# Token-norm Gram matrix rebuilt from centred values and a reciprocal variance, off the log/exp path

A Trainium2 kernel in raw Bass, reviewed for correctness before it was run.

## The reference

~~~python
import numpy as np
import jax
import jax.numpy as jnp
def _softmax(x, axis=-1):
    return jax.nn.softmax(x, axis=axis)
def _gelu(x):
    return jax.nn.gelu(x, approximate=True)
def _silu(x):
    return jax.nn.silu(x)
def _sigmoid(x):
    return jax.nn.sigmoid(x)
def _layernorm(x, axis=-1, eps=1e-05):
    m = jnp.mean(x, axis=axis, keepdims=True)
    v = jnp.var(x, axis=axis, keepdims=True)
    return (x - m) / jnp.sqrt(v + eps)
def _scatter_add(tgt, idx, src, axis=0):
    return tgt.at[idx].add(src)
def _segment_sum(src, seg, n):
    return jax.ops.segment_sum(src, seg, n)
kernel_name = 'mk_conv_attn_hybrid_d2_conv_nchw128_r4_dfda26'
def setup_inputs(seed: int=0):
    np.random.seed(seed)
    _w = jnp.asarray
    def _rec_inputs():
        import jax
        import jax.numpy as jnp
        _gk = jax.random.key(seed)
        x = -0.0005207 + 1.001 * jax.random.normal(jax.random.fold_in(_gk, 1), (4, 32, 16, 16), jnp.float32)
        return x
    x = _rec_inputs()
    def _L0_conv_setup():
        import jax, jax.numpy as jnp
        import numpy as np
        EPS = 1e-05
        def instance_norm(x, gamma, beta):
            mu = jnp.mean(x, axis=(2, 3), keepdims=True)
            var = jnp.var(x, axis=(2, 3), keepdims=True)
            xh = (x - mu) * jax.lax.rsqrt(var + EPS)
            return xh * gamma[None, :, None, None] + beta[None, :, None, None]
        def conv1x1(x, w, b):
            return jnp.einsum('bchw,oc->bohw', x, w) + b[None, :, None, None]
        key = jax.random.key(seed)
        ks = jax.random.split(key, 16)
        B, C, H, W = (4, 32, 16, 16)
        s = 1.0 / np.sqrt(C)
        inp = {'x': jax.random.normal(ks[0], (B, C, H, W), jnp.float32), 'in_gamma': jnp.ones((C,), jnp.float32), 'in_beta': jnp.zeros((C,), jnp.float32), 'wq': jax.random.uniform(ks[1], (C, C), jnp.float32, -s, s), 'bq': jax.random.uniform(ks[2], (C,), jnp.float32, -s, s), 'wk': jax.random.uniform(ks[3], (C, C), jnp.float32, -s, s), 'bk': jax.random.uniform(ks[4], (C,), jnp.float32, -s, s), 'wv': jax.random.uniform(ks[5], (C, C), jnp.float32, -s, s), 'bv': jax.random.uniform(ks[6], (C,), jnp.float32, -s, s), 'wo': jax.random.uniform(ks[7], (C, C), jnp.float32, -s, s), 'bo': jax.random.uniform(ks[8], (C,), jnp.float32, -s, s), 'w_cbr': jax.random.uniform(ks[9], (C, C), jnp.float32, -s, s), 'b_cbr': jax.random.uniform(ks[10], (C,), jnp.float32, -s, s), 'g_cbr': jnp.ones((C,), jnp.float32), 'be_cbr': jnp.zeros((C,), jnp.float32)}
        return inp
    _L0_conv_all = _L0_conv_setup()
    _L0_conv_in = {k: v for k, v in _L0_conv_all.items() if k in ('in_gamma', 'in_beta', 'wq', 'bq', 'wk', 'bk', 'wv', 'bv', 'wo', 'bo', 'w_cbr', 'b_cbr', 'g_cbr', 'be_cbr')}
    del _L0_conv_all
    def _L1_attn_setup():
        import jax, jax.numpy as jnp
        import numpy as np
        key = jax.random.key(seed)
        x = jax.random.normal(key, (4, 1024, 32), dtype=jnp.float32)
        return {'x': x}
    _L1_attn_all = _L1_attn_setup()
    _L1_attn_in = {k: v for k, v in _L1_attn_all.items() if k in ()}
    del _L1_attn_all
    def _L1_ffn_setup():
        import jax, jax.numpy as jnp
        import numpy as np
        B, S, D, E, H, O, K = (128, 512, 32, 16, 128, 32, 8)
        key = jax.random.key(seed)
        k0, k1, k2, k3 = jax.random.split(key, 4)
        x = jax.random.normal(k0, (B, S, D), dtype=jnp.float32)
        gate_w = jax.random.normal(k1, (E, D), dtype=jnp.float32) * (1.0 / np.sqrt(D))
        gate_b = jnp.zeros((E,), dtype=jnp.float32)
        weight1 = jax.random.uniform(k2, (E, D + 1, H), dtype=jnp.float32, minval=-1.0, maxval=1.0) * (1.0 / np.sqrt(D + 1))
        weight2 = jax.random.uniform(k3, (E, H + 1, O), dtype=jnp.float32, minval=-1.0, maxval=1.0) * (1.0 / np.sqrt(H + 1))
        return {'x': x, 'gate_w': gate_w, 'gate_b': gate_b, 'weight1': weight1, 'weight2': weight2}
    _L1_ffn_all = _L1_ffn_setup()
    _L1_ffn_in = {k: v for k, v in _L1_ffn_all.items() if k in ('gate_w', 'gate_b', 'weight1', 'weight2')}
    del _L1_ffn_all
    return {'x': x, 'L0_conv_in_gamma': _L0_conv_in['in_gamma'], 'L0_conv_in_beta': _L0_conv_in['in_beta'], 'L0_conv_wq': _L0_conv_in['wq'], 'L0_conv_bq': _L0_conv_in['bq'], 'L0_conv_wk': _L0_conv_in['wk'], 'L0_conv_bk': _L0_conv_in['bk'], 'L0_conv_wv': _L0_conv_in['wv'], 'L0_conv_bv': _L0_conv_in['bv'], 'L0_conv_wo': _L0_conv_in['wo'], 'L0_conv_bo': _L0_conv_in['bo'], 'L0_conv_w_cbr': _L0_conv_in['w_cbr'], 'L0_conv_b_cbr': _L0_conv_in['b_cbr'], 'L0_conv_g_cbr': _L0_conv_in['g_cbr'], 'L0_conv_be_cbr': _L0_conv_in['be_cbr'], 'L1_ffn_gate_w': _L1_ffn_in['gate_w'], 'L1_ffn_gate_b': _L1_ffn_in['gate_b'], 'L1_ffn_weight1': _L1_ffn_in['weight1'], 'L1_ffn_weight2': _L1_ffn_in['weight2']}
def reference(x, L0_conv_in_gamma, L0_conv_in_beta, L0_conv_wq, L0_conv_bq, L0_conv_wk, L0_conv_bk, L0_conv_wv, L0_conv_bv, L0_conv_wo, L0_conv_bo, L0_conv_w_cbr, L0_conv_b_cbr, L0_conv_g_cbr, L0_conv_be_cbr, L1_ffn_gate_w, L1_ffn_gate_b, L1_ffn_weight1, L1_ffn_weight2):
    import jax
    import jax.numpy as jnp
    def _L0_conv_ref(x, in_gamma, in_beta, wq, bq, wk, bk, wv, bv, wo, bo, w_cbr, b_cbr, g_cbr, be_cbr):
        import jax, jax.numpy as jnp
        import numpy as np
        EPS = 1e-05
        def instance_norm(x, gamma, beta):
            mu = jnp.mean(x, axis=(2, 3), keepdims=True)
            var = jnp.var(x, axis=(2, 3), keepdims=True)
            xh = (x - mu) * jax.lax.rsqrt(var + EPS)
            return xh * gamma[None, :, None, None] + beta[None, :, None, None]
        def conv1x1(x, w, b):
            return jnp.einsum('bchw,oc->bohw', x, w) + b[None, :, None, None]
        B, C, H, W = x.shape
        x_norm = instance_norm(x, in_gamma, in_beta)
        q = conv1x1(x_norm, wq, bq)
        k = conv1x1(x_norm, wk, bk)
        v = conv1x1(x_norm, wv, bv)
        N = H * W
        q = q.reshape(B, C, N).transpose(0, 2, 1)
        k = k.reshape(B, C, N)
        v = v.reshape(B, C, N).transpose(0, 2, 1)
        attn = jnp.einsum('bnc,bcm->bnm', q, k) * C ** (-0.5)
        attn = jax.nn.softmax(attn, axis=-1)
        o = jnp.einsum('bnm,bmc->bnc', attn, v)
        o = o.transpose(0, 2, 1).reshape(B, C, H, W)
        o = conv1x1(o, wo, bo)
        o = o + x
        cbr = jax.nn.relu(instance_norm(conv1x1(o, w_cbr, b_cbr), g_cbr, be_cbr))
        return o + cbr
    def _L1_attn_ref(x):
        import jax, jax.numpy as jnp
        import numpy as np
        scores = jnp.einsum('btd,bsd->bts', x, x)
        out = jnp.einsum('bts,bsd->btd', scores, x)
        return out
    def _L1_ffn_ref(x, gate_w, gate_b, weight1, weight2):
        import jax, jax.numpy as jnp
        import numpy as np
        B, S, D, E, H, O, K = (128, 512, 32, 16, 128, 32, 8)
        Bn, Sn, Dn = x.shape
        logits = jnp.einsum('bsd,ed->bse', x, gate_w) + gate_b
        probs = jax.nn.softmax(logits, axis=1)
        vals, idx = jax.lax.top_k(probs.transpose(0, 2, 1), K)
        topv = vals.transpose(0, 2, 1)
        topi = idx.transpose(0, 2, 1)
        flat_idx = topi.reshape(Bn, K * E)
        gathered = jnp.take_along_axis(x, flat_idx[:, :, None], axis=1)
        gathered = gathered.reshape(Bn, K, E, Dn)
        pooled = jnp.einsum('bked,bke->bed', gathered, topv)
        ones = jnp.ones((E, Bn, 1), dtype=x.dtype)
        h = jnp.concatenate([pooled.transpose(1, 0, 2), ones], axis=-1)
        h = jax.nn.gelu(jnp.einsum('ebd,edh->ebh', h, weight1), approximate=False)
        h = jnp.concatenate([h, ones], axis=-1)
        out = jnp.einsum('ebh,eho->ebo', h, weight2)
        out = out.transpose(1, 0, 2)
        weighted = jnp.einsum('beo,bke->bkeo', out, topv).reshape(Bn, K * E, O)
        outputs = jnp.zeros((Bn, Sn, O), dtype=x.dtype)
        outputs = outputs.at[jnp.arange(Bn)[:, None], flat_idx].add(weighted)
        return outputs
    def _gn(v, G=32, eps=1e-05):
        B_, C_, H_, W_ = v.shape
        g = v.reshape(B_, G, C_ // G, H_, W_)
        m = jnp.mean(g, axis=(2, 3, 4), keepdims=True)
        s = jnp.var(g, axis=(2, 3, 4), keepdims=True)
        return ((g - m) / jnp.sqrt(s + eps)).reshape(v.shape)
    def _ln_c(v, eps=1e-06):
        m = jnp.mean(v, axis=1, keepdims=True)
        s = jnp.var(v, axis=1, keepdims=True)
        return (v - m) / jnp.sqrt(s + eps)
    def _ln_t(v, eps=1e-05):
        m = jnp.mean(v, axis=-1, keepdims=True)
        s = jnp.var(v, axis=-1, keepdims=True)
        return (v - m) / jnp.sqrt(s + eps)
    def _to_tokens(v):
        B_, C_, H_, W_ = v.shape
        return v.reshape(B_, C_, H_ * W_).transpose(0, 2, 1)
    def _from_tokens(t, like):
        B_, C_, H_, W_ = like.shape
        return t.transpose(0, 2, 1).reshape(B_, C_, H_, W_)
    x = _L0_conv_ref(x, L0_conv_in_gamma, L0_conv_in_beta, L0_conv_wq, L0_conv_bq, L0_conv_wk, L0_conv_bk, L0_conv_wv, L0_conv_bv, L0_conv_wo, L0_conv_bo, L0_conv_w_cbr, L0_conv_b_cbr, L0_conv_g_cbr, L0_conv_be_cbr)
    t = _to_tokens(x)
    t = t + _L1_attn_ref(_ln_t(t))
    t = t + _L1_ffn_ref(_ln_t(t), L1_ffn_gate_w, L1_ffn_gate_b, L1_ffn_weight1, L1_ffn_weight2)
    x = _from_tokens(t, x)
    return x
_drawn_inputs = setup_inputs
def setup_inputs(seed=0):
    import zlib
    import numpy as np
    out = dict(_drawn_inputs(seed))
    spreads = {'L0_conv_in_gamma': (1.0, 0.6),
     'L0_conv_in_beta': (0.0, 0.1),
     'L0_conv_g_cbr': (1.0, 0.2),
     'L0_conv_be_cbr': (0.0, 0.1),
     'L1_ffn_gate_b': (0.0, 0.8)}
    factors = {'L0_conv_bq': 8.0,
     'L0_conv_bk': 64.0,
     'L0_conv_b_cbr': 64.0,
     'L1_ffn_gate_w': 64.0,
     'L1_ffn_weight1': 64.0,
     'L1_ffn_weight2': 64.0}
    for name, (base, spread) in spreads.items():
        noise = np.random.default_rng([zlib.crc32(name.encode()), seed]).standard_normal(out[name].shape)
        drawn = base * np.exp(spread * noise) if base else spread * noise
        out[name] = jnp.asarray(drawn.astype(out[name].dtype))
    for name, factor in factors.items():
        out[name] = (out[name] * factor).astype(out[name].dtype)
    return out
~~~

## The kernel before

This version passed the check below.

~~~python
from contextlib import ExitStack
import numpy as np
import concourse.bass as bass
from concourse import mybir
F32 = mybir.dt.float32
ALU = mybir.AluOpType
ACT = mybir.ActivationFunctionType
AX = mybir.AxisListType
B, C, N = 4, 32, 256
P = B * C
J = N // P
E, H, K = 16, 128, 8
EP = 32
GE = P // C
NG = E // GE
EPS = 1e-5
TAKEN = -3.0e38
WARM = [14, 0, 6, 4, 0, 0, 6, 8, 4, 2, 1, 6, 0]
VEC = ["in_gamma", "in_beta", "bq", "bk", "bv", "bo", "g_cbr", "be_cbr", "gate_b"]
MAT = ["wv", "woT", "wcT"]
CON = ["ident", "center", "mean", "block", "gateT"]
def hybrid_block(nc, xv, wqk, mats, bcb, cons, masks, w1, w2, rows, out):
    with ExitStack() as ctx:
        def sb(name, shape):
            return ctx.enter_context(nc.sbuf_tensor(name, shape, F32))
        names = """x_in wqk_in wvo_in ident_in cons_in masks_in w1_in w2_in rows_in bcbr_in out_done
            eps_set ysq_eps hdiag_zero qm_zero
            stats agg lnv rstd xcen_ready xn_ready
            prod1_mm vmat0_mm prod1_ready vmat0_ready prod2_mm prod2_ready bias1_mm bias1_ready xres_ready
            q_mm k_mm q_ready k_ready v_mm vu_ready vo_ready
            s_mm max_ready exp_ready pt_mm pt_dve pt_act pv_mm pv0_mm rsum_ready
            onu_ready ono_ready u_mm o_mm ustats uagg lnu urstd ucen_ready uaff urelu y_ready
            yc_mm ysq_ready yvar_ready lny yrstd_ready xt_ready g_mm g_ready xc_mm xc_ready
            tc_mm tsq_ready tcs_ready var_mm raw_mm lnt trstd_ready logits_ready
            x2c_ready x2t_mm x2t_ready top_ready negmax_ready gexp_ready gsum_ready taken_ready
            wm_ready grec_ready wt_mm wt_dve wt_act pool_mm rep_ready rept_mm pool_ready h_mm h_ready
            z_mm place_ready zsel_ready zsum_ready z_ready f_mm final_dve final_act"""
        s = {n: ctx.enter_context(nc.semaphore(n)) for n in names.split()}
        ps = ctx.enter_context(nc.psum_tensor("ps", [P, 8, 512], F32))
        xvec = sb("xvec", [P, N + len(VEC)])
        xs = xvec[:, 0:N]
        qkv = sb("qkv", [P, 2, P])
        mat = sb("mat", [P, len(MAT), P])
        con = sb("con", [P, len(CON), P])
        v = {n: xvec[:, N + i:N + i + 1] for i, n in enumerate(VEC)}
        m = {n: mat[:, i, :] for i, n in enumerate(MAT)} | {"wqT": qkv[:, 0, :], "wkT": qkv[:, 1, :]}
        c = {n: con[:, i, :] for i, n in enumerate(CON)}
        msk = sb("msk", [P, E * B + GE])
        w1s = sb("w1s", [P, NG, H])
        w2s = sb("w2s", [P, E, C])
        row = sb("row", [E, 4, P])
        bcbr = sb("bcbr", [P, P])
        idle = nc.const_aps.tensor(1.0, [P, 2 * P], mybir.dt.bfloat16)
        eps = sb("eps", [P, P])
        bst, bag = sb("bst", [P, 6]), sb("bag", [P, 2])
        rstd, xcen = sb("rstd", [P, 1]), sb("xcen", [P, N])
        xn = sb("xn", [P, N])
        prod1 = sb("prod1", [P, P])
        vmat = sb("vmat", [P, 2, P])
        bias1 = sb("bias1", [P, 1])
        xres = sb("xres", [P, N])
        qm = sb("qm", [P, B, N])
        k = sb("k", [P, N])
        vt = sb("vt", [P, J, B, 2 * C])
        nmx, rsum = sb("nmx", [P, B, J]), sb("rsum", [P, J, B])
        prob = sb("prob", [P, B, J, N])
        pt = sb("pt", [P, B, J, N])
        rs = sb("rs", [P, J, B])
        on = sb("on", [P, 2, J, P])
        ubst, ubag = sb("ubst", [P, J, 6]), sb("ubag", [P, 2])
        urstd, ucen = sb("urstd", [P, 1]), sb("ucen", [P, J, P])
        uaff = sb("uaff", [P, J, P])
        y = sb("y", [P, N])
        ysq = sb("ysq", [P, J, B, C + 1])
        yvar, yrstd = sb("yvar", [P, J, B]), sb("yrstd", [P, J, B])
        xt = sb("xt", [P, J, B, C])
        gbd = sb("gbd", [P, P])
        xc = sb("xc", [P, N])
        tsq, tcs = sb("tsq", [P, N]), sb("tcs", [P, N])
        trstd, logit = sb("trstd", [P, N]), sb("logit", [P, N])
        x2c = sb("x2c", [P, N])
        x2t = sb("x2t", [P, J, B, C])
        top, negmax, gsum, grec = sb("top", [P, K]), sb("negmax", [P, 1]), sb("gsum", [P, 1]), sb("grec", [P, 1])
        gcopy = sb("gcopy", [P, N])
        gexp, taken, wm = sb("gexp", [P, N]), sb("taken", [P, N]), sb("wm", [P, N])
        wt = sb("wt", [P, J, B, EP])
        rep = sb("rep", [P, GE, C])
        pooled = sb("pooled", [P, NG, GE, B])
        hdiag = sb("hdiag", [P, NG, P])
        place = sb("place", [P, GE])
        zsel, zsum = sb("zsel", [P, GE, C]), sb("zsum", [P, C])
        zbd = sb("zbd", [P, B, C])
        fin = sb("fin", [P, N])
        def bank(i, n=512, at=0):
            return ps[:, i, at:at + n]
        def img(t, b):
            return t[b * C:(b + 1) * C, :]
        def chunk(t, j):
            return t[:, j * P:(j + 1) * P]
        SCORES, PT = [0, 1, 2, 6], [4, 5, 2, 7]
        Q, KK = bank(4, N), bank(5, N)
        PROD1, VO, PROD2, BIAS1 = bank(6, P), bank(1, P), bank(3, P), bank(2, 1)
        V = bank(7).rearrange("p (i k b c) -> p i k b c", i=J, k=2, b=B)
        O = [[bank(j, (B - 1) * 2 * C), bank([5, 2][j], 2 * C)] for j in range(J)]
        O = [[o.rearrange("p (b c) -> p b c", c=2 * C) for o in oj] for oj in O]
        U, OO = ps[:, 3:3 + J, 0:P], bank(6, N)
        YC = ps[:, 5:5 + J, 0:P].rearrange("p j (b c) -> p j b c", b=B)
        G, XC, TC = bank(2, P), [bank(4, P), bank(6, P)], [bank(7, P), bank(3, P)]
        LNV, LNU, LNY = bank(7, 1), bank(7, 1), bank(5, J * B, N).rearrange("p (j b) -> p j b", j=J)
        T = ps[:, 0:J, 0:P]
        VAR, RAW, X2T = [bank(5, P), bank(2, P)], bank(4, N), bank(6, N)
        WT = ps[:, 5:5 + J, 0:P]
        POOL, REPT, Z = bank(4, C), bank(6, P), bank(7, GE * C)
        HH = [bank(2, E * B // 2), bank(5, E * B // 2)]
        block = ctx.enter_context(nc.Block())
        @block.sync
        def _(sp):
            sp.dma_start(xvec[:, :], xv).then_inc(s["x_in"], 16)
            sp.dma_start(mat[:, :, :], mats).then_inc(s["wvo_in"], 16)
            sp.dma_start(qkv[:, :, :], wqk).then_inc(s["wqk_in"], 16)
            sp.dma_start(con[:, :, :], cons).then_inc(s["cons_in"], 16)
            sp.dma_start(bcbr[:, :], bcb).then_inc(s["bcbr_in"], 16)
            sp.dma_start(row[:, :, :], rows).then_inc(s["rows_in"], 16)
            sp.dma_start(msk[:, :], masks).then_inc(s["masks_in"], 16)
            sp.dma_start(w1s[:, :, :], w1).then_inc(s["w1_in"], 16)
            sp.dma_start(w2s[:, :, :], w2).then_inc(s["w2_in"], 16)
            sp.wait_ge(s["final_dve"], 1)
            sp.wait_ge(s["final_act"], 1)
            sp.dma_start(out, fin[:, :]).then_inc(s["out_done"], 16)
            sp.wait_ge(s["out_done"], 16)
        @block.gpsimd
        def _(pool):
            nc.gpsimd.memset(eps[:, :], EPS).then_inc(s["eps_set"], 1)
            nc.gpsimd.memset(ysq[:, :, :, C:], EPS).then_inc(s["ysq_eps"], 1)
            nc.gpsimd.memset(qm[:, :, :], 0.0).then_inc(s["qm_zero"], 1)
            nc.gpsimd.memset(hdiag[:, :, :], 0.0).then_inc(s["hdiag_zero"], 1)
            pool.wait_ge(s["trstd_ready"], J)
            pool.wait_ge(s["tcs_ready"], J)
            nc.gpsimd.tensor_tensor(x2c[:, :], tcs[:, :], trstd[:, :], ALU.mult).then_inc(s["x2c_ready"], 1)
        @block.scalar
        def _(act):
            nc.scalar.preload_act_table_set("natural_log_exp_and_others")
            def rsqrt(dst, var, log, logged, done, bias=eps[:, 0:1]):
                nc.scalar.activation(log, var, ACT.Ln, bias=bias).then_inc(logged, 1)
                act.wait_ge(logged, 1)
                nc.scalar.activation(dst, log, ACT.Exp, scale=-0.5).then_inc(done, 1)
            act.wait_ge(s["agg"], 1)
            act.wait_ge(s["eps_set"], 1)
            rsqrt(rstd[:, :], bag[:, 1:2], LNV, s["lnv"], s["rstd"])
            act.wait_ge(s["prod1_mm"], 1)
            nc.scalar.copy(prod1[:, :], PROD1).then_inc(s["prod1_ready"], 1)
            act.wait_ge(s["vmat0_mm"], 1)
            nc.scalar.copy(vmat[:, 0, :], VO).then_inc(s["vmat0_ready"], 1)
            act.wait_ge(s["prod2_mm"], 1)
            nc.scalar.copy(vmat[:, 1, :], PROD2).then_inc(s["prod2_ready"], 1)
            act.wait_ge(s["k_mm"], 1)
            nc.scalar.activation(k[:, :], KK, ACT.Identity, bias=v["bk"]).then_inc(s["k_ready"], 1)
            act.wait_ge(s["bias1_mm"], 1)
            nc.scalar.activation(bias1[:, :], BIAS1, ACT.Identity, bias=v["bo"]).then_inc(s["bias1_ready"], 1)
            act.wait_ge(s["bias1_ready"], 1)
            nc.scalar.activation(xres[:, :], xs[:, :], ACT.Identity, bias=bias1[:, :]).then_inc(s["xres_ready"], 1)
            for b in range(B):
                act.wait_ge(s["max_ready"], b + 1)
                for j in range(J):
                    nc.scalar.activation(prob[:, b, j, :], bank(SCORES[b], N, j * N), ACT.Exp, bias=nmx[:, b, j:j + 1],
                                         accum_out=rsum[:, j, b:b + 1]).then_inc(s["exp_ready"], 1)
                if b == 0 and j == J - 1:
                    act.wait_ge(s["vu_ready"], 1)
                    nc.scalar.copy(vt[:, :, :, 0:C], V[:, :, 0, :, :]).then_inc(s["vo_ready"], 1)
            act.wait_ge(s["pt_mm"], B)
            nc.scalar.copy(pt[:, B - 1, :, :].rearrange("p i n -> p (i n)"), bank(PT[B - 1])).then_inc(s["pt_act"], 1)
            act.wait_ge(s["uagg"], 1)
            rsqrt(urstd[:, :], ubag[:, 1:2], LNU, s["lnu"], s["urstd"])
            act.wait_ge(s["ucen_ready"], 1)
            act.wait_ge(s["urstd"], 1)
            nc.scalar.activation(uaff[:, 1, :], ucen[:, 1, :], ACT.Relu, scale=urstd[:, :],
                                 bias=v["be_cbr"]).then_inc(s["urelu"], 1)
            for j in range(J):
                act.wait_ge(s["yc_mm"], j + 1)
                nc.scalar.activation(ysq[:, j, :, 0:C], YC[:, j, :, :], ACT.Square, scale=float(C) ** -0.5)\
                    .then_inc(s["ysq_ready"], 1)
            act.wait_ge(s["yvar_ready"], J)
            rsqrt(yrstd[:, :, :], yvar[:, :, :], LNY, s["lny"], s["yrstd_ready"], bias=0.0)
            for j in range(J):
                act.wait_ge(s["xc_mm"], j + 1)
                nc.scalar.copy(chunk(xc, j), XC[j]).then_inc(s["xc_ready"], 1)
            act.wait_ge(s["tc_mm"], 1)
            nc.scalar.activation(chunk(tsq, 0), TC[0], ACT.Square).then_inc(s["tsq_ready"], 1)
            act.wait_ge(s["tc_mm"], 2)
            nc.scalar.activation(chunk(tsq, 1), TC[1], ACT.Square).then_inc(s["tsq_ready"], 1)
            for j in range(J):
                act.wait_ge(s["var_mm"], j + 1)
                nc.scalar.activation(VAR[j], VAR[j], ACT.Ln).then_inc(s["lnt"], 1)
            for j in range(J):
                act.wait_ge(s["lnt"], j + 1)
                nc.scalar.activation(chunk(trstd, j), VAR[j], ACT.Exp, scale=-0.5)\
                    .then_inc(s["trstd_ready"], 1)
            act.wait_ge(s["negmax_ready"], 1)
            nc.scalar.activation(gexp[:, :], logit[:, :], ACT.Exp, bias=negmax[:, :]).then_inc(s["gexp_ready"], 1)
            act.wait_ge(s["x2t_mm"], 1)
            nc.scalar.copy(x2t[:, :, :, :].rearrange("p j b c -> p (j b c)"), X2T).then_inc(s["x2t_ready"], 1)
            act.wait_ge(s["gexp_ready"], 1)
            nc.scalar.activation(gcopy[:, :], gexp[:, :], ACT.Copy, accum_out=gsum[:, :]).then_inc(s["gsum_ready"], 1)
            act.wait_ge(s["wt_mm"], 2)
            nc.scalar.copy(wt[:, 1, :, :].rearrange("p b e -> p (b e)"), WT[:, 1, :]).then_inc(s["wt_act"], 1)
            nc.scalar.preload_act_table(ACT.Gelu)
            hd = hdiag[:, :, :]
            for half in range(2):
                act.wait_ge(s["h_mm"], half + 1)
                if half == 0:
                    act.wait_ge(s["hdiag_zero"], 1)
                columns = bass.AP(hd.tensor, hd.offset + half * (NG // 2) * (P + GE),
                                [list(hd.ap[0]), [P + GE, NG // 2], [1, GE], [EP, B]])
                nc.scalar.activation(columns, HH[half].rearrange("p (g e b) -> p g e b", e=GE, b=B),
                                     ACT.Gelu).then_inc(s["h_ready"], 1)
            act.wait_ge(s["f_mm"], 2)
            nc.scalar.copy(fin[:, P:2 * P], T[:, 1, :]).then_inc(s["final_act"], 1)
        @block.vector
        def _(dve):
            dve.wait_ge(s["x_in"], 16)
            nc.vector.bn_stats(bst[:, :], xs[:, :]).then_inc(s["stats"], 1)
            dve.wait_ge(s["stats"], 1)
            nc.vector.bn_aggr(bag[:, :], bst[:, :]).then_inc(s["agg"], 1)
            dve.wait_ge(s["agg"], 1)
            nc.vector.tensor_scalar(xcen[:, :], xs[:, :], bag[:, 0:1], v["in_gamma"],
                                    ALU.subtract, ALU.mult).then_inc(s["xcen_ready"], 1)
            dve.wait_ge(s["rstd"], 1)
            dve.wait_ge(s["xcen_ready"], 1)
            nc.vector.tensor_scalar(xn[:, :], xcen[:, :], rstd[:, :], v["in_beta"],
                                    ALU.mult, ALU.add).then_inc(s["xn_ready"], 1)
            dve.wait_ge(s["q_mm"], 1)
            dve.wait_ge(s["qm_zero"], 1)
            for b in range(B):
                nc.vector.tensor_scalar(img(qm[:, b, :], b), img(Q, b), img(v["bq"], b), float(C) ** -0.5,
                                        ALU.add, ALU.mult).then_inc(s["q_ready"], 1)
            def take_max(b):
                dve.wait_ge(s["s_mm"], b + 1)
                nc.vector.tensor_reduce(nmx[:, b, :], bank(SCORES[b]).rearrange("p (j m) -> p j m", j=J),
                                        AX.X, ALU.max, negate=True).then_inc(s["max_ready"], 1)
            def take_pt(b):
                dve.wait_ge(s["pt_mm"], b + 1)
                nc.vector.tensor_copy(pt[:, b, :, :].rearrange("p i n -> p (i n)"), bank(PT[b]))\
                    .then_inc(s["pt_dve"], 1)
            take_max(0)
            dve.wait_ge(s["v_mm"], 1)
            dve.wait_ge(s["bcbr_in"], 16)
            nc.vector.tensor_tensor(vt[:, :, :, C:2 * C], V[:, :, 1, :, :],
                                    bcbr[:, :].rearrange("p (b c) -> p b c", b=B).unsqueeze(1)
                                    .to_broadcast([P, J, B, C]), ALU.add).then_inc(s["vu_ready"], 1)
            take_max(1)
            take_max(2)
            take_pt(0)
            take_max(3)
            take_pt(1)
            take_pt(2)
            dve.wait_ge(s["exp_ready"], J * B)
            nc.vector.reciprocal(rs[:, :, :], rsum[:, :, :]).then_inc(s["rsum_ready"], 1)
            def normalise(kind, j, last):
                at, n = (B - 1, 1) if last else (0, B - 1)
                return nc.vector.tensor_tensor(on[:, kind, j, :].rearrange("p (b c) -> p b c", b=B)[:, at:at + n, :],
                                               O[j][int(last)][:, :, kind * C:(kind + 1) * C],
                                               rs[:, j, at:at + n].unsqueeze(2).to_broadcast([P, n, C]), ALU.mult)
            dve.wait_ge(s["pv_mm"], B - 1)
            dve.wait_ge(s["rsum_ready"], 1)
            for j in range(J):
                normalise(1, j, last=False).then_inc(s["onu_ready"], 1)
            dve.wait_ge(s["pv0_mm"], 1)
            normalise(1, 0, last=True).then_inc(s["onu_ready"], 1)
            normalise(0, 0, last=False).then_inc(s["ono_ready"], 1)
            dve.wait_ge(s["pv_mm"], B)
            normalise(1, 1, last=True).then_inc(s["onu_ready"], 1)
            normalise(0, 0, last=True).then_inc(s["ono_ready"], 1)
            for last in (False, True):
                normalise(0, 1, last).then_inc(s["ono_ready"], 1)
            for j in range(J):
                dve.wait_ge(s["u_mm"], j + 1)
                nc.vector.bn_stats(ubst[:, j, :], U[:, j, :]).then_inc(s["ustats"], 1)
            dve.wait_ge(s["ustats"], J)
            nc.vector.bn_aggr(ubag[:, :], ubst[:, :, :].rearrange("p j s -> p (j s)")).then_inc(s["uagg"], 1)
            dve.wait_ge(s["uagg"], 1)
            nc.vector.scalar_tensor_tensor(ucen[:, :, :], U, ubag[:, 0:1],
                                           v["g_cbr"].unsqueeze(2).to_broadcast([P, J, P]),
                                           ALU.subtract, ALU.mult).then_inc(s["ucen_ready"], 1)
            dve.wait_ge(s["urstd"], 1)
            dve.wait_ge(s["ucen_ready"], 1)
            nc.vector.tensor_scalar(uaff[:, 0, :], ucen[:, 0, :], urstd[:, :],
                                    v["be_cbr"], ALU.mult, ALU.add).then_inc(s["uaff"], 1)
            dve.wait_ge(s["uaff"], 1)
            dve.wait_ge(s["o_mm"], 1)
            nc.vector.scalar_tensor_tensor(chunk(y, 0), uaff[:, 0, :], 0.0, chunk(OO, 0), ALU.max, ALU.add)\
                .then_inc(s["y_ready"], 1)
            dve.wait_ge(s["urelu"], 1)
            nc.vector.tensor_tensor(chunk(y, 1), uaff[:, 1, :], chunk(OO, 1), ALU.add).then_inc(s["y_ready"], 1)
            for j in range(J):
                dve.wait_ge(s["ysq_ready"], j + 1)
                if j == 0:
                    dve.wait_ge(s["ysq_eps"], 1)
                nc.vector.tensor_reduce(yvar[:, j, :], ysq[:, j, :, :], AX.X, ALU.add)\
                    .then_inc(s["yvar_ready"], 1)
            dve.wait_ge(s["yrstd_ready"], 1)
            for j in range(J):
                nc.vector.tensor_tensor(xt[:, j, :, :], YC[:, j, :, :],
                                        yrstd[:, j, :].unsqueeze(2).to_broadcast([P, B, C]),
                                        ALU.mult).then_inc(s["xt_ready"], 1)
            dve.wait_ge(s["g_mm"], J)
            dve.wait_ge(s["cons_in"], 16)
            nc.vector.tensor_tensor(gbd[:, :], G, c["block"], ALU.mult).then_inc(s["g_ready"], 1)
            for j in range(J):
                dve.wait_ge(s["tsq_ready"], j + 1)
                nc.vector.tensor_copy(chunk(tcs, j), TC[j]).then_inc(s["tcs_ready"], 1)
            for j in range(J):
                dve.wait_ge(s["trstd_ready"], j + 1)
                if j == 0:
                    dve.wait_ge(s["raw_mm"], J)
                nc.vector.tensor_tensor(chunk(logit, j), chunk(RAW, j), chunk(trstd, j), ALU.mult)\
                    .then_inc(s["logits_ready"], 1)
            dve.wait_ge(s["logits_ready"], J)
            nc.vector.max(top[:, :], logit[:, :]).then_inc(s["top_ready"], 1)
            dve.wait_ge(s["top_ready"], 1)
            nc.vector.scalar_tensor_tensor(negmax[:, :], top[:, 0:1], v["gate_b"], v["gate_b"], ALU.add,
                                           ALU.subtract, reverse1=True).then_inc(s["negmax_ready"], 1)
            nc.vector.match_replace(taken[:, :], top[:, :], logit[:, :], TAKEN).then_inc(s["taken_ready"], 1)
            dve.wait_ge(s["gexp_ready"], 1)
            dve.wait_ge(s["taken_ready"], 1)
            for j in range(J):
                nc.vector.scalar_tensor_tensor(chunk(wm, j), chunk(taken, j), TAKEN, chunk(gexp, j),
                                               ALU.is_equal, ALU.mult).then_inc(s["wm_ready"], 1)
            dve.wait_ge(s["gsum_ready"], 1)
            nc.vector.reciprocal(grec[:, :], gsum[:, :]).then_inc(s["grec_ready"], 1)
            dve.wait_ge(s["wt_mm"], 1)
            nc.vector.tensor_copy(wt[:, 0, :, :].rearrange("p b e -> p (b e)"), WT[:, 0, :])\
                .then_inc(s["wt_dve"], 1)
            dve.wait_ge(s["pool_mm"], 1)
            dve.wait_ge(s["grec_ready"], 1)
            nc.vector.tensor_tensor(rep[:, :, :], POOL.unsqueeze(1).to_broadcast([P, GE, C]),
                                    grec[:, :].unsqueeze(2).to_broadcast([P, GE, C]),
                                    ALU.mult).then_inc(s["rep_ready"], 1)
            dve.wait_ge(s["rept_mm"], 1)
            dve.wait_ge(s["masks_in"], 16)
            nc.vector.tensor_tensor(pooled[:, :, :, :],
                                    REPT.rearrange("p (b e) -> p b e", b=B)[:, :, 0:E]
                                    .rearrange("p b (g e) -> p g e b", g=NG),
                                    msk[:, 0:E * B].rearrange("p (g e b) -> p g e b", g=NG, e=GE),
                                    ALU.mult).then_inc(s["pool_ready"], 1)
            nc.vector.tensor_tensor(place[:, :], msk[:, E * B:], grec[:, :].to_broadcast([P, GE]), ALU.mult)\
                .then_inc(s["place_ready"], 1)
            dve.wait_ge(s["z_mm"], 1)
            dve.wait_ge(s["place_ready"], 1)
            nc.vector.tensor_tensor(zsel[:, :, :], Z.rearrange("p (e c) -> p e c", e=GE),
                                    place[:, :].unsqueeze(2).to_broadcast([P, GE, C]),
                                    ALU.mult).then_inc(s["zsel_ready"], 1)
            dve.wait_ge(s["zsel_ready"], 1)
            nc.vector.tensor_reduce(zsum[:, :], zsel[:, :, :].rearrange("p e c -> p c e"), AX.X, ALU.add)\
                .then_inc(s["zsum_ready"], 1)
            dve.wait_ge(s["zsum_ready"], 1)
            nc.vector.tensor_tensor(zbd[:, :, :], zsum[:, :].unsqueeze(1).to_broadcast([P, B, C]),
                                    c["block"].rearrange("p (b c) -> p b c", b=B), ALU.mult)\
                .then_inc(s["z_ready"], 1)
            dve.wait_ge(s["f_mm"], 1)
            nc.vector.tensor_copy(fin[:, 0:P], T[:, 0, :]).then_inc(s["final_dve"], 1)
        @block.tensor
        def _(pe):
            mm = nc.tensor.matmul
            def keep_warm(n, at=3):
                for _ in range(n):
                    mm(bank(at, 2 * P), idle[:, 0:P], idle, start=True, stop=True)
            keep_warm(WARM[0], at=0)
            pe.wait_ge(s["wvo_in"], 16)
            pe.wait_ge(s["x_in"], 16)
            mm(PROD1, m["woT"], m["wv"], start=True, stop=True).then_inc(s["prod1_mm"], 1)
            mm(VO, m["wv"], m["woT"], start=True, stop=True).then_inc(s["vmat0_mm"], 1)
            mm(BIAS1, m["woT"], v["bv"], start=True, stop=True).then_inc(s["bias1_mm"], 1)
            keep_warm(WARM[12], at=0)
            pe.wait_ge(s["prod1_ready"], 1)
            mm(PROD2, prod1[:, :], m["wcT"], start=True, stop=True).then_inc(s["prod2_mm"], 1)
            pe.wait_ge(s["xn_ready"], 1)
            pe.wait_ge(s["wqk_in"], 16)
            mm(KK, m["wkT"], xn[:, :], start=True, stop=True).then_inc(s["k_mm"], 1)
            mm(Q, m["wqT"], xn[:, :], start=True, stop=True).then_inc(s["q_mm"], 1)
            pe.wait_ge(s["prod2_ready"], 1)
            pe.wait_ge(s["vmat0_ready"], 1)
            for i in range(J):
                last = mm(V[:, i, :, :, :].rearrange("p k b c -> p (k b c)"), chunk(xn, i),
                          vmat[:, :, :].rearrange("p k c -> p (k c)"), start=True, stop=True)
            last.then_inc(s["v_mm"], 1)
            def scores(b):
                pe.wait_ge(s["q_ready"], b + 1)
                for j in range(J):
                    last = mm(bank(SCORES[b], N, j * N), chunk(qm[:, b, :], j), k[:, :], start=True, stop=True)
                last.then_inc(s["s_mm"], 1)
            def transposes(b):
                pe.wait_ge(s["exp_ready"], J * (b + 1))
                if b == 0:
                    pe.wait_ge(s["cons_in"], 16)
                for j in range(J):
                    for i in range(J):
                        last = nc.tensor.transpose(bank(PT[b], P, i * N + j * P), chunk(prob[:, b, j, :], i),
                                                   c["ident"])
                last.then_inc(s["pt_mm"], 1)
            def attend(b):
                if b < B - 1:
                    pe.wait_ge(s["pt_dve"], b + 1)
                    if b == 0:
                        pe.wait_ge(s["vo_ready"], 1)
                else:
                    pe.wait_ge(s["pt_act"], 1)
                for j in range(J):
                    for i in range(J):
                        last = mm(O[j][b // (B - 1)][:, b % (B - 1), :], chunk(pt[:, b, i, :], j), vt[:, i, b, :],
                                  start=(i == 0), stop=(i == J - 1))
                    if b == B - 1 and j == 0:
                        last.then_inc(s["pv0_mm"], 1)
                last.then_inc(s["pv_mm"], 1)
            def start_u(j):
                mm(U[:, j, :], m["wcT"], chunk(xres, j), start=True, stop=False, skip_group_check=True)
            pe.wait_ge(s["k_ready"], 1)
            scores(0)
            scores(1)
            pe.wait_ge(s["xres_ready"], 1)
            scores(2)
            start_u(0)
            transposes(0)
            scores(3)
            transposes(1)
            attend(0)
            transposes(2)
            attend(1)
            transposes(3)
            start_u(1)
            attend(2)
            attend(3)
            for j in range(J):
                pe.wait_ge(s["onu_ready"], J + j + 1)
                mm(U[:, j, :], on[:, 1, j, :], c["ident"], start=False, stop=True,
                   skip_group_check=True).then_inc(s["u_mm"], 1)
            for j in range(J):
                mm(chunk(OO, j), c["ident"], chunk(xres, j), start=(j == 0), stop=False, skip_group_check=True)
            for j in range(J):
                pe.wait_ge(s["ono_ready"], 2 * (j + 1))
                last = mm(chunk(OO, j), on[:, 0, j, :], c["ident"], start=False, stop=True,
                          skip_group_check=True)
            last.then_inc(s["o_mm"], 1)
            keep_warm(WARM[2], at=5)
            for j in range(J):
                pe.wait_ge(s["y_ready"], j + 1)
                mm(YC[:, j, :, :].rearrange("p b c -> p (b c)"), chunk(y, j), c["center"],
                   start=True, stop=True).then_inc(s["yc_mm"], 1)
            for j in range(J):
                mm(TC[j], c["center"], chunk(y, j), start=True, stop=False, skip_group_check=True)
            for j in range(J):
                mm(T[:, j, :], c["ident"], chunk(y, j), start=True, stop=False, skip_group_check=True)
            keep_warm(WARM[3], at=2)
            for j in range(J):
                pe.wait_ge(s["xt_ready"], j + 1)
                xtj = xt[:, j, :, :].rearrange("p b c -> p (b c)")
                mm(G, xtj, xtj, start=(j == 0), stop=(j == J - 1)).then_inc(s["g_mm"], 1)
                nc.tensor.transpose(XC[j], xtj, c["ident"]).then_inc(s["xc_mm"], 1)
            mm(VAR[0], c["mean"], eps[:, :], start=True, stop=False, skip_group_check=True)
            pe.wait_ge(s["g_ready"], 1)
            for j in range(J):
                pe.wait_ge(s["xc_ready"], j + 1)
                mm(TC[j], gbd[:, :], chunk(xc, j), start=False, stop=True, skip_group_check=True)\
                    .then_inc(s["tc_mm"], 1)
            mm(VAR[1], c["mean"], eps[:, :], start=True, stop=False, skip_group_check=True)
            for j in range(J):
                pe.wait_ge(s["tsq_ready"], j + 1)
                mm(VAR[j], c["mean"], chunk(tsq, j), start=False, stop=True, skip_group_check=True)\
                    .then_inc(s["var_mm"], 1)
            for j in range(J):
                pe.wait_ge(s["tcs_ready"], j + 1)
                mm(chunk(RAW, j), c["gateT"], chunk(tcs, j), start=True, stop=True).then_inc(s["raw_mm"], 1)
            for j in range(J):
                mm(T[:, j, :], gbd[:, :], chunk(xc, j), start=False, stop=False, skip_group_check=True)
            pe.wait_ge(s["rows_in"], 16)
            mm(Z, row[:, 3, :], row[:, 1, 0:C].unsqueeze(1).to_broadcast([E, GE, C]), start=True,
               stop=False, skip_group_check=True)
            keep_warm(WARM[6])
            pe.wait_ge(s["x2c_ready"], 1)
            for j in range(J):
                last = nc.tensor.transpose(chunk(X2T, j), chunk(x2c, j), c["ident"])
            last.then_inc(s["x2t_mm"], 1)
            pe.wait_ge(s["trstd_ready"], J)
            mm(HH[0], row[:, 0, :], row[:, 2, 0:E * B // 2], start=True, stop=False, skip_group_check=True)
            keep_warm(WARM[7])
            for j in range(J):
                pe.wait_ge(s["wm_ready"], j + 1)
                if j == 0:
                    pe.wait_ge(s["x2t_ready"], 1)
                nc.tensor.transpose(WT[:, j, :], chunk(wm, j), c["ident"]).then_inc(s["wt_mm"], 1)
            keep_warm(WARM[8])
            pe.wait_ge(s["wt_act"], 1)
            pe.wait_ge(s["wt_dve"], 1)
            for b in range(B):
                for j in range(J):
                    last = mm(img(POOL, b), wt[:, j, b, :], x2t[:, j, b, :], start=(j == 0), stop=(j == J - 1))
            last.then_inc(s["pool_mm"], 1)
            mm(HH[1], row[:, 0, :], row[:, 2, E * B // 2:E * B], start=True, stop=False, skip_group_check=True)
            keep_warm(WARM[9])
            pe.wait_ge(s["rep_ready"], 1)
            nc.tensor.transpose(REPT, rep[:, :, :].rearrange("p g c -> p (g c)"), c["ident"])\
                .then_inc(s["rept_mm"], 1)
            keep_warm(WARM[9])
            pe.wait_ge(s["pool_ready"], 1)
            pe.wait_ge(s["w1_in"], 16)
            for g in range(NG):
                half, at = g // (NG // 2), g % (NG // 2) * GE * B
                last = mm(HH[half][:, at:at + GE * B], w1s[:, g, :],
                          pooled[:, g, :, :].rearrange("p e b -> p (e b)"),
                          start=False, stop=True, skip_group_check=True)
                if g % (NG // 2) == NG // 2 - 1:
                    last.then_inc(s["h_mm"], 1)
            keep_warm(WARM[10])
            for g in range(NG):
                pe.wait_ge(s["h_ready"], g // (NG // 2) + 1)
                if g == 0:
                    pe.wait_ge(s["w2_in"], 16)
                last = mm(Z, hdiag[:, g, :], w2s[:, g * GE:(g + 1) * GE, :].rearrange("p e c -> p (e c)"),
                          start=False, stop=(g == NG - 1), skip_group_check=True)
            last.then_inc(s["z_mm"], 1)
            keep_warm(WARM[11])
            pe.wait_ge(s["z_ready"], 1)
            for j in range(J):
                mm(T[:, j, :], zbd[:, :, :].rearrange("p b c -> p (b c)"), chunk(wm, j),
                   start=False, stop=True, skip_group_check=True).then_inc(s["f_mm"], 1)
def kernel(**inputs):
    import concourse.bacc as bacc
    from concourse.bass_utils import run_bass_kernel_spmd
    a = {n: np.asarray(t) for n, t in inputs.items()}
    f = np.float32
    def tiled(t):
        return np.tile(t, B)
    def diagonal(t):
        d = np.zeros((B, C, B, t.shape[1]), f)
        for b in range(B):
            d[b, :, b, :] = t
        return d.reshape(P, -1)
    L = "L0_conv_"
    gate_b = np.zeros(EP, f)
    gate_b[:E] = a["L1_ffn_gate_b"]
    cols = [a[L + n] for n in VEC[:-1]] + [gate_b]
    vecs = np.stack([tiled(t) for t in cols], axis=1)
    gateT = np.zeros((C, EP), f)
    gateT[:, :E] = a["L1_ffn_gate_w"].T
    xv = np.concatenate([a["x"].reshape(P, N), vecs], axis=1)
    wqk = np.stack([diagonal(a[L + "wq"].T), diagonal(a[L + "wk"].T)], axis=1)
    mats = np.stack([diagonal(t) for t in (a[L + "wv"], a[L + "wo"].T, a[L + "w_cbr"].T)], axis=1)
    blk = diagonal(np.ones((C, C), f))
    cons = np.stack([np.eye(P, dtype=f), np.eye(P, dtype=f) - blk / f(C), blk / f(C), blk,
                     diagonal(gateT)], axis=1)
    masks = np.zeros((P, E * B + GE), f)
    masks[:, :E * B] = np.broadcast_to(np.eye(GE, dtype=f)[:, None, None, :, None],
                                     (GE, C, NG, GE, B)).reshape(P, E * B)
    for b in range(B):
        masks[b * EP:b * EP + E, E * B:] = np.tile(np.eye(GE, dtype=f), (NG, 1))
    w1, w2 = a["L1_ffn_weight1"], a["L1_ffn_weight2"]
    w1g = np.ascontiguousarray(w1[:, :C, :].reshape(NG, GE, C, H).transpose(1, 2, 0, 3).reshape(P, NG, H))
    w2g = np.ascontiguousarray(w2[:, :H, :].transpose(1, 0, 2))
    rows = np.zeros((E, 4, P), f)
    rows[:, 0, :] = w1[:, C, :]
    rows[:, 1, :C] = w2[:, H, :]
    rows[:, 2, :E * B] = np.repeat(np.eye(E, dtype=f), B, axis=1)
    for b in range(B):
        rows[:, 3, b * EP:b * EP + E] = np.eye(E, dtype=f)
    arrays = {"xv": xv, "wqk": wqk, "mats": mats,
              "bcb": np.tile(a[L + "b_cbr"], (P, B)), "cons": cons,
              "masks": masks, "w1": w1g, "w2": w2g, "rows": rows}
    nc = bacc.Bacc("TRN2", target_bir_lowering=False, num_devices=1)
    args = [nc.dram_tensor(n, t.shape, F32, kind="ExternalInput").ap() for n, t in arrays.items()]
    args.append(nc.dram_tensor("out", (P, N), F32, kind="ExternalOutput").ap())
    hybrid_block(nc, *args)
    r = run_bass_kernel_spmd(nc, [arrays], core_ids=[0])
    return r.results[0]["out"].reshape(B, C, 16, 16)
~~~

## The change

The Gram matrix `G` used to be the product of the normalised tokens `xt` with themselves, so it had to wait for the Ln/Exp pair that yields `yrstd`. Since `xt` is `YC * yrstd` and `yrstd` squared is `1/yvar`, the same masked blocks come from an unscaled copy `ycs` as one operand and `yw = YC * (1/yvar)` as the other. ScalarE makes the copy, VectorE makes the reciprocal and the product, and TensorE can start `G` while ScalarE is still computing `yrstd`. `xt` is then needed only for the two transposes into `XC`.

~~~diff
--- before.py
+++ after.py
@@ -29,9 +29,9 @@
             prod1_mm vmat0_mm prod1_ready vmat0_ready prod2_mm prod2_ready bias1_mm bias1_ready xres_ready
             q_mm k_mm q_ready k_ready v_mm vu_ready vo_ready
             s_mm max_ready exp_ready pt_mm pt_dve pt_act pv_mm pv0_mm rsum_ready
             onu_ready ono_ready u_mm o_mm ustats uagg lnu urstd ucen_ready uaff urelu y_ready
-            yc_mm ysq_ready yvar_ready lny yrstd_ready xt_ready g_mm g_ready xc_mm xc_ready
+            yc_mm ysq_ready yvar_ready ycs_ready yr2_ready yw_ready lny yrstd_ready xt_ready g_mm g_ready xc_mm xc_ready
             tc_mm tsq_ready tcs_ready var_mm raw_mm lnt trstd_ready logits_ready
             x2c_ready x2t_mm x2t_ready top_ready negmax_ready gexp_ready gsum_ready taken_ready
             wm_ready grec_ready wt_mm wt_dve wt_act pool_mm rep_ready rept_mm pool_ready h_mm h_ready
             z_mm place_ready zsel_ready zsum_ready z_ready f_mm final_dve final_act"""
@@ -71,8 +71,9 @@
         urstd, ucen = sb("urstd", [P, 1]), sb("ucen", [P, J, P])
         uaff = sb("uaff", [P, J, P])
         y = sb("y", [P, N])
         ysq = sb("ysq", [P, J, B, C + 1])
+        ycs, yw, yr2 = sb("ycs", [P, J, B, C]), sb("yw", [P, J, B, C]), sb("yr2", [P, J, B])
         yvar, yrstd = sb("yvar", [P, J, B]), sb("yrstd", [P, J, B])
         xt = sb("xt", [P, J, B, C])
         gbd = sb("gbd", [P, P])
         xc = sb("xc", [P, N])
@@ -178,8 +179,10 @@
             for j in range(J):
                 act.wait_ge(s["yc_mm"], j + 1)
                 nc.scalar.activation(ysq[:, j, :, 0:C], YC[:, j, :, :], ACT.Square, scale=float(C) ** -0.5)\
                     .then_inc(s["ysq_ready"], 1)
+            for j in range(J):
+                nc.scalar.copy(ycs[:, j, :, :], YC[:, j, :, :]).then_inc(s["ycs_ready"], 1)
             act.wait_ge(s["yvar_ready"], J)
             rsqrt(yrstd[:, :, :], yvar[:, :, :], LNY, s["lny"], s["yrstd_ready"], bias=0.0)
             for j in range(J):
                 act.wait_ge(s["xc_mm"], j + 1)
@@ -296,10 +299,19 @@
                 if j == 0:
                     dve.wait_ge(s["ysq_eps"], 1)
                 nc.vector.tensor_reduce(yvar[:, j, :], ysq[:, j, :, :], AX.X, ALU.add)\
                     .then_inc(s["yvar_ready"], 1)
-            dve.wait_ge(s["yrstd_ready"], 1)
-            for j in range(J):
+            dve.wait_ge(s["yvar_ready"], J)
+            nc.vector.reciprocal(yr2[:, :, :], yvar[:, :, :]).then_inc(s["yr2_ready"], 1)
+            dve.wait_ge(s["yr2_ready"], 1)
+            dve.wait_ge(s["ycs_ready"], J)
+            for j in range(J):
+                nc.vector.tensor_tensor(yw[:, j, :, :], YC[:, j, :, :],
+                                        yr2[:, j, :].unsqueeze(2).to_broadcast([P, B, C]),
+                                        ALU.mult).then_inc(s["yw_ready"], 1)
+            for j in range(J):
+                if j == 0:
+                    dve.wait_ge(s["yrstd_ready"], 1)
                 nc.vector.tensor_tensor(xt[:, j, :, :], YC[:, j, :, :],
                                         yrstd[:, j, :].unsqueeze(2).to_broadcast([P, B, C]),
                                         ALU.mult).then_inc(s["xt_ready"], 1)
             dve.wait_ge(s["g_mm"], J)
@@ -450,12 +462,17 @@
             for j in range(J):
                 mm(T[:, j, :], c["ident"], chunk(y, j), start=True, stop=False, skip_group_check=True)
             keep_warm(WARM[3], at=2)
             for j in range(J):
+                pe.wait_ge(s["yw_ready"], j + 1)
+                if j == 0:
+                    pe.wait_ge(s["ycs_ready"], J)
+                mm(G, ycs[:, j, :, :].rearrange("p b c -> p (b c)"), yw[:, j, :, :].rearrange("p b c -> p (b c)"),
+                   start=(j == 0), stop=(j == J - 1)).then_inc(s["g_mm"], 1)
+            for j in range(J):
                 pe.wait_ge(s["xt_ready"], j + 1)
-                xtj = xt[:, j, :, :].rearrange("p b c -> p (b c)")
-                mm(G, xtj, xtj, start=(j == 0), stop=(j == J - 1)).then_inc(s["g_mm"], 1)
-                nc.tensor.transpose(XC[j], xtj, c["ident"]).then_inc(s["xc_mm"], 1)
+                nc.tensor.transpose(XC[j], xt[:, j, :, :].rearrange("p b c -> p (b c)"), c["ident"])\
+                    .then_inc(s["xc_mm"], 1)
             mm(VAR[0], c["mean"], eps[:, :], start=True, stop=False, skip_group_check=True)
             pe.wait_ge(s["g_ready"], 1)
             for j in range(J):
                 pe.wait_ge(s["xc_ready"], j + 1)
~~~

## The check

The check is the build for the chip, then a run in the instruction-level simulator with its race detector on. The run must end, and the outputs must be finite and agree with the reference within bounds. The ways it can end:

A. it passes
B. a data race: two accesses to the same memory (SBUF, PSUM or DRAM) that nothing orders, a PSUM bank conflict among them
C. a semaphore race: a wait that different increments can meet, or an increment or clear that is not ordered with a wait and can change what the wait sees
D. deadlock or hang: instructions wait on each other for ever, whether the build finds the cycle, the simulator stops, or the run times out
E. NaN or inf turns up in an output or on the way
F. wrong values: finite, but they differ from the reference by more than the check allows
G. a read of memory that was never written or still holds another tile's data, or an access out of bounds
H. the build refuses the kernel: no space, an operand or instruction that the hardware rules do not allow, or a check of the builder such as low-precision accumulation
I. the chip stops the program with an error

## The review, before the run

**Algebra and layout.** `G[a,b]` becomes the sum over tokens of `ycs[n,a] * yw[n,b]`. Inside one image's block, `yr2[n,j,b]` is a single value per token, so the sum equals that of `xt*xt`. Cross-image blocks now differ from before, but `gbd` multiplies by `c["block"]` and removes them. `yvar` already holds the epsilon through the extra column of `ysq`, so the reciprocal is finite. Shapes are `[P, B, C]` against a broadcast `[P, B]`, as in the `xt` line. Safe.

**Semaphore counts.** `ycs_ready` reaches 2 and is waited at `J`. `yr2_ready` reaches 1 and is waited at 1. `yw_ready` reaches 2 and is waited at 1 then 2. `g_mm` still reaches 2, `xt_ready` 2 and `xc_mm` 2. Each has one incrementing engine. Safe.

**Deadlock.** ScalarE issues the copies before it waits for `yvar_ready`, and they need only `yc_mm`. VectorE needs `ycs_ready` and its own results. TensorE needs `yw_ready`, then `xt_ready`. There is no cycle.

**SBUF.** `yvar` is read by VectorE's reciprocal and ScalarE's Ln, both after `yvar_ready` is 2. `ycs` and `yw` are fully written before `G` reads them. The extra space is about 2 KiB per partition. Safe.

**PSUM on the TensorE side.**
- `G` is bank 2, after the warm-up matmuls on the same engine. VectorE reads it after `g_mm` 2.
- `XC[1]` is bank 6, over `YC[:,1]`. It waits for `xt_ready` 2, which follows all VectorE reads of bank 6, and the ScalarE copies are covered by `ycs_ready`.
- `VAR[0]` in bank 5 comes after `xt_ready` 2, which implies that `yrstd` is finished.

**PSUM between ScalarE and VectorE, bank 5.** `YC = ps[:, 5:5 + J, 0:P]` puts chunk 0 in bank 5, columns 0 to 127. `LNY` is `bank(5, J * B, N)`, the same bank at columns 256 to 263, on all 128 partitions. `rsqrt` has Ln write `LNY` and Exp read it back.

In the old code VectorE first read `YC` here after `dve.wait_ge(s["yrstd_ready"], 1)`, so both `LNY` accesses were finished. That wait now sits in the later `xt` loop. The new `yw` loop reads `YC[:, 0, :, :]` after only `yr2_ready` and `ycs_ready`.

`ycs_ready` covers the ScalarE copies but not the two instructions that follow them. Ln needs `yvar_ready` 2, which VectorE has already signalled before its reciprocal. Nothing orders Ln or Exp against `yw` for j=0, in either direction.

**Do they overlap in time?** Each ScalarE copy of 128 columns from PSUM takes roughly 250 ns. The `yvar` reduction of 132 elements and the tiny reciprocal fit beside the copies. Both engines are therefore released at about the end of the second copy. Ln then writes bank 5, and Exp reads it, while `yw` streams 128 columns from bank 5 for about 250 ns. Overlap is the expected case.

The Trainium skill's PSUM page says two engines on one bank and quadrant collide even at disjoint columns, and that software must guard by bank rather than address.

The rest of the kernel follows that rule. `vu_ready` separates VectorE and ScalarE reads of disjoint columns of `V`. `tsq_ready` separates two readers of `TC`. `raw_mm` is waited at `J` because both `RAW` chunks share bank 4. A trace of the old version found no unordered same-bank pair, so its pass does not show that such a pair is tolerated.

**Numerics.** A direct reciprocal should be at least as accurate as the square of a Ln/Exp result. A shift in top-k selection is possible but unlikely.

**Least trust:** the `yw` product for j=0 against `rsqrt(..., LNY, ...)` on bank 5. Moving `LNY` to an idle bank, or to SBUF, would remove the conflict.

Chances: A 10%, B 84%, C 1%, D 1%, E 1%, F 1%, G 0.5%, H 1%, I 0.5%.

Forecast: B

## The result

The version failed with a data race.

~~~text
PsumBankConflict: PSUM bank conflict (core 0): DVE READ(ps) and the earlier Activation READ(ps) both use PSUM bank 5, partitions 0-31, and nothing orders them: the earlier instruction is Activation instruction #27 and engine DVE is only synchronized with Activation instructions through #25. Two engines may not access one 2048-byte PSUM bank within the same 32-partition quadrant at the same time, reads included and whether or not their bytes overlap (here partitions 0-127 on Activation and 0-127 on DVE): the bank is one single-ported RAM per partition and the hardware does not arbitrate. On trn2 the NEFF runs to completion and NRT reports TRAINIUM_NC_ERROR_TYPE_PSUM_COLLISION (NRT_EXEC_COMPLETED_WITH_ERR, code 1004), a colliding read can return corrupted data and a colliding Activation or DVE write is mostly dropped; measured for every pairing of a PE write, an Activation read or write and a DVE read or write in one block, clean across quadrants and across banks. Order the two with a semaphore wait, or put them on different banks. (neuron-cc's scheduler fences such pairs, in a pass concourse does not run; Tile serializes the accesses to each PSUM bank.)
Prior Instruction I-126 : ACT Activation wait:S[lny]>=1 out=[dt.float32@yrstd_set:[[8, 128], [1, 8]]] in=[dt.float32@ps_set+2816:[[4096, 128], [1, 8]], 0, -0.5, 0] func=ActivationFunctionType.Exp  update:S[yrstd_ready]++1
Current Instruction I-232 : DVE TensorTensor wait:S[ycs_ready]>=2 out=[dt.float32@yw_set:[[256, 128], [1, 128]]] in=[dt.float32@ps_set+2560:[[4096, 128], [1, 128]], dt.float32@yr2_set:[[8, 128], [1, 4], [0, 32]]] op=AluOpType.mult  update:S[yw_ready]++1
~~~

## The repair

A later version passed the same check. Against the failing version:

~~~diff
--- before.py
+++ after.py
@@ -107,7 +107,7 @@
         U, OO = ps[:, 3:3 + J, 0:P], bank(6, N)
         YC = ps[:, 5:5 + J, 0:P].rearrange("p j (b c) -> p j b c", b=B)
         G, XC, TC = bank(2, P), [bank(4, P), bank(6, P)], [bank(7, P), bank(3, P)]
-        LNV, LNU, LNY = bank(7, 1), bank(7, 1), bank(5, J * B, N).rearrange("p (j b) -> p j b", j=J)
+        LNV, LNU, LNY = bank(7, 1), bank(7, 1), bank(4, J * B).rearrange("p (j b) -> p j b", j=J)
         T = ps[:, 0:J, 0:P]
         VAR, RAW, X2T = [bank(5, P), bank(2, P)], bank(4, N), bank(6, N)
         WT = ps[:, 5:5 + J, 0:P]
~~~

## Why

**What shares bank 5.** `YC = ps[:, 5:5 + J, 0:P]` puts token chunk 0 in bank 5, columns 0 to 127. The failing version also had `LNY` as `bank(5, J * B, N)`, eight columns of the same bank from column 256. The helper `rsqrt(yrstd[:, :, :], yvar[:, :, :], LNY, ...)` makes ScalarE write `LNY` with Ln and read it back with Exp, on all 128 partitions.

**What used to order them.** In the version that passed, VectorE waited at `dve.wait_ge(s["yrstd_ready"], 1)` before its first read of `YC`. That semaphore is raised by the Exp, so both `LNY` accesses were over. The change moved this wait into the `xt` loop and put a new `yw` loop in front, which reads `YC[:, 0, :, :]` after only `yr2_ready` and `ycs_ready`.

**How the message follows.** The offsets match. `ps_set+2560` is 5 × 512, the start of `YC` chunk 0, so instruction I-232 is the j=0 trip of the `yw` loop. `ps_set+2816` is 5 × 512 + 256, which is `LNY`, and I-126 is the Exp that waits on `lny`.

The ScalarE activations and copies, counted from 1 without the table preloads, give these numbers:

- 1 to 8: the first Ln and Exp, three copies, `k`, `bias1` and `xres`;
- 9 to 18: two Exps, the `vt` copy, six Exps and the `pt` copy;
- 19 to 21: the second Ln and Exp, and the Relu;
- 22 to 25: the two Squares, then the two `ycs` copies;
- 26 and 27: the Ln into `LNY` and the Exp out of it.

Waiting for `ycs_ready` at 2 therefore synchronises VectorE through #25. The Exp is #27, which is what the tool reports. `yr2_ready` is VectorE's own and adds nothing about ScalarE. ScalarE's last wait on VectorE before the Ln and the Exp is `yvar_ready`, raised before the `yw` product, so no order runs the other way either.

The Ln (#26) writes the same bank and is just as unordered against the `yw` read. The tool names the Exp, and the message does not say why that one.

**The repair.** One line changes: `LNY` becomes `bank(4, J * B)`. Bank 5 is then touched in this window by ScalarE only through the Squares and `ycs` copies, which `ycs_ready` at `J` orders before VectorE's reads.

Bank 4 is free at that moment. Its last use was `U[:, 1, :]` (`U` covers banks 3 and 4), last read by VectorE's `ucen` product. ScalarE waits for `ucen_ready` before its Relu, and VectorE raises `yvar_ready` later still. Its next use is the transpose into `XC[0]`, which waits for `xt_ready`. That in turn follows `yrstd_ready`, so the Exp has finished reading. While Ln and Exp run, TensorE's outputs go to banks 7, 3, 0, 1 and 2. The conflict is removed, not hidden, and the early start of `G` is kept. The passing run agrees.

The new `ycs`, `yw` and `yr2` buffers, the reciprocal, the `G` operands and the split PE loop were left as they were and are not the fault. Moving the `yrstd_ready` wait back in front of the `yw` loop should also order the pair, at the cost of the overlap (not run).

**Not settled.** The message shows a missing order. It does not show how far the two reads overlapped in time.

## On a chip

Yes, whenever the two accesses really overlap: the Trainium skill's PSUM page reports that ScalarE and VectorE on one bank and quadrant collide at disjoint columns too, reads against reads included, ending in status 1004 with mostly wrong data read, while a write that collided only with a read landed intact. Here that could corrupt `yw`, and so `G`, or the logarithm as the Exp reads it, and so `yrstd`. No chip run of this kernel is shown.

## The review in hindsight

The review forecast the right letter and named the pair that the tool reported. The deciding step was to follow the wait that had moved: "That wait now sits in the later `xt` loop." It then asked what the replacement wait covers: "`ycs_ready` covers the ScalarE copies but not the two instructions that follow them." Placing `YC` chunk 0 and `LNY` as column ranges of bank 5, and judging by bank instead of by address, made the conflict visible although no bytes are shared. It also named moving `LNY` to an idle bank as a remedy, which is what the repair did.

The estimate of about 250 ns per instruction was not needed. The tool's complaint rests on the absence of an order, and its message neither confirms nor refutes "Overlap is the expected case."

## What to carry to other kernels

When a wait is moved later or replaced by an earlier signal, list everything the old wait covered, scratch accesses included, and find what orders each of them now. For PSUM, list accesses by bank and 32-partition quadrant: a few scratch columns parked in the spare part of a bank still conflict with another engine's unordered read of its other columns in the same quadrant. A semaphore raised by a compute instruction of another engine orders at most the instructions up to that one, not those issued next. When scratch moves to another bank, check that bank's last reader and next writer as well.
